# A change to a kernel

A Trainium2 kernel in raw Bass. Each change is traced through the code before it is run; then its result is given, and at the end why.

## The inputs

From the reference program:

~~~python
kernel_name = 'mk_lm_tower_d1_tok_ids4096_r4_dd9431'
~~~

The reference program's inputs, by name, type and shape:

~~~text
x: int32 [2, 2048]
L0_tok_W: float32 [1024, 4100]
L0_tok_b: float32 [1024]
L0_attn_w_qkv: float32 [1536, 1024]
L0_attn_b_qkv: float32 [1536]
L0_attn_w_o: float32 [1024, 1024]
L0_attn_b_o: float32 [1024]
L0_ffn_W_base: float32 [1024, 1024]
L0_ffn_b_base: float32 [1024]
L0_ffn_enc0: float32 [32, 1024]
L0_ffn_enc1: float32 [8, 1024]
L0_ffn_coefs0: float32 [3, 1024, 32]
L0_ffn_coefs1: float32 [3, 1024, 8]
L0_ffn_mask0: bool [3, 1024, 32]
L0_ffn_mask1: bool [3, 1024, 8]
~~~

## The kernel

This version passes the check below. Parts that the changes do not touch are left out, as marked.

~~~python
from contextlib import ExitStack
import numpy as np
import concourse.bass as bass
from concourse import mybir
P = 128
F32 = mybir.dt.float32
F32R = mybir.dt.float32r
BF16 = mybir.dt.bfloat16
I32 = mybir.dt.int32
U8 = mybir.dt.uint8
ALU = mybir.AluOpType
ACT = mybir.ActivationFunctionType
AX = mybir.AxisListType.X
BATCH, SEQ, D, VOCAB, ORDER = 2, 2048, 1024, 1024, 4
HEADS, KV_HEADS, HD = 32, 8, 32
GROUP = HEADS // KV_HEADS
Q_DIM, KV_DIM = HEADS * HD, KV_HEADS * HD
QKV_DIM = Q_DIM + 2 * KV_DIM
EPS = 1e-5
R0, R1, E = 32, 8, 3
R = R0 + R1
SCALING = 16.0 / 32.0
DC = D // P
TOKENS = BATCH * SEQ
CT = 512
CHUNKS = TOKENS // CT
TPC = CT // P
QK_TILES = (Q_DIM + KV_DIM) // P
Q_TILES = Q_DIM // P
TILES = TOKENS // P
W_SLOTS = 4
# ... lines 32 to 37 stand in the diff
MASKED = -1e30
K_ROWS, M_ROW = 96, 96
class Steps:
    def __init__(self, eng, sem, base):
        self.eng, self.sem, self.at = eng, sem, base
    def do(self, ins):
        self.at = self.at + 1
        ins.then_inc(self.sem, 1)
        self.eng.wait_ge(self.sem, self.at)
def pass_waits(eng, passed):
    eng.sem_inc(passed, 1)
def part_a(nc, x_ctx, tables, tok_b, w_qkv_t, b_qk, b_v, rope, h_dram, q_hi, q_lo, k_hi, k_lo, v_dram, ident_in):
    with ExitStack() as ctx:
        sb = lambda n, s, d: ctx.enter_context(nc.sbuf_tensor(n, s, d))
        sem = lambda n: ctx.enter_context(nc.semaphore(n))
        w_hi = sb("w_hi", [P, DC, QKV_DIM], F32R)
        w_lo = sb("w_lo", [P, DC, QKV_DIM], F32R)
        x_hi = sb("x_hi", [P, DC, CT], F32R)
        x_lo = sb("x_lo", [P, DC, CT], F32R)
        hbuf = sb("hbuf", [P, TPC, D], F32)
        xn = sb("xn", [P, TPC, D], F32)
        tab = sb("tab", [P, 2, CT], F32)
        rotation = sb("rotation", [P, 6, CT], F32)
        qf, qsw, qrot = (rotation[:, 2 * k:2 * k + 2, :] for k in range(3))
        rot_hi = sb("rot_hi", [P, 2, CT], F32R)
        rot_lo = sb("rot_lo", [P, 2, CT], F32R)
        vt = sb("vt", [P, V_SLOTS, KV_HEADS, HD], F32)
        tokb = sb("tokb", [P, D], F32)
        bqk = sb("bqk", [P, QK_TILES], F32)
        bv = sb("bv", [P, KV_DIM], F32)
        ident = sb("ident", [P, P], F32)
        idx_all = sb("idx_all", [P, CHUNKS, TPC * ORDER], I32)
        idx = sb("idx", [P, TPC * ORDER], I32)
        stats = sb("stats", [P, 2, 6], F32)
        mv = sb("mv", [P, 2], F32)
        var = sb("var", [P, 1], F32)
        std = sb("std", [P, 1], F32)
        rstd = sb("rstd", [P, 2], F32)
        shift = sb("shift", [P, 2], F32)
        w_in = [buf[:, s * QKV_DIM:(s + 1) * QKV_DIM]
                for buf in (xn[:].rearrange("p t d -> p (t d)"), rotation[:].rearrange("p s t -> p (s t)"))
                for s in range(W_SLOTS // 2)]
        tr_ps = ctx.enter_context(nc.psum_tensor("tr_ps", [P, 2, DC, P], F32))
        qk_ps = ctx.enter_context(nc.psum_tensor("qk_ps", [P, 2, CT], F32))
        v_ps = ctx.enter_context(nc.psum_tensor("v_ps", [P, 2, 512], F32))
        consts = sem("consts")
        w_loaded = [sem(f"w_loaded{s}") for s in range(W_SLOTS)]
        w_hi_done, w_lo_done = sem("w_hi_done"), sem("w_lo_done")
# ... lines 86 to 89 left out
        norm_ready, xn_ready, tr_ready = sem("norm_ready"), sem("xn_ready"), sem("tr_ready")
        x_hi_done, x_lo_done = sem("x_hi_done"), sem("x_lo_done")
# ... lines 92 to 96 left out
        dve_passed, pool_passed = sem("dve_passed"), sem("pool_passed")
        v_ready, v_done = sem("v_ready"), sem("v_done")
        v_stored = [sem(f"v_stored{s}") for s in range(V_SLOTS)]
        EMPTY = 16
        AHEAD = 2
        block = ctx.enter_context(nc.Block())
        @block.sync
        def _(sp):
            sp.dma_start(idx_all[:], x_ctx).then_inc(idx_loaded, 16)
            sp.dma_start(ident[:], ident_in).then_inc(consts, 16)
            sp.dma_start(tokb[:], tok_b.rearrange("(a d) -> a d", a=1).broadcast_to([P, D])).then_inc(consts, 16)
            sp.dma_start(bqk[:], b_qk).then_inc(consts, 16)
            sp.dma_start(bv[:], b_v.rearrange("(a d) -> a d", a=1).broadcast_to([P, KV_DIM])).then_inc(consts, 16)
            for c in range(DC):
                if c >= W_SLOTS:
                    sp.wait_ge(w_lo_done, c - W_SLOTS + 1)
                sp.dma_start(w_in[c % W_SLOTS], w_qkv_t[c * P:(c + 1) * P, :]).then_inc(w_loaded[c % W_SLOTS], 16)
            sp.dma_start(tab[:], rope[0]).then_inc(tab_loaded, 16)
            def store_h(m, t):
                sp.wait_ge(h_ready, m * TPC + t + 1)
                sp.dma_start(h_dram[bass.ds(m * CT + t * P, P), :], hbuf[:, t, :]).then_inc(h_stored, 16)
            def store_rotated(n, f):
                sp.wait_ge(rlo_done, n * QK_TILES + f + 1)
                hi, lo, row = (q_hi, q_lo, f * P) if f < Q_TILES else (k_hi, k_lo, (f - Q_TILES) * P)
                at = (slice(None), bass.ds((n % QC) * CT, CT))
                for dst, src in ((hi, rot_hi), (lo, rot_lo)):
                    dst_rows = dst[bass.ds((n // QC) * (Q_DIM if f < Q_TILES else KV_DIM) + row, P), :]
                    sp.dma_start(dst_rows[at], src[:, f % 2, :].bitcast(F32)).then_inc(rot_stored[f % 2], 16)
            def chunk(n, last):
                for f in range(QK_TILES):
                    if not last and f in NORM_BEHIND:
                        store_h(n + 1, NORM_BEHIND.index(f))
                    store_rotated(n, f)
                if not last:
                    sp.wait_ge(rot_done, (n + 1) * QK_TILES + AHEAD)
                    sp.dma_start(tab[:], rope[n + 1]).then_inc(tab_loaded, 16)
                for t in range(TPC):
                    sp.wait_ge(v_done, n * TPC + t + 1 + AHEAD)
                    to = v_dram[bass.ds((n // QC) * KV_HEADS, KV_HEADS), :, bass.ds((n % QC) * TPC + t, 1), :]
# ... lines 136 to 139 left out
            with sp.Fori(0, CHUNKS - 1) as n:
                chunk(n, False)
            chunk(CHUNKS - 1, True)
            sp.wait_ge(h_stored, 16 * TILES)
            for s in range(2):
                sp.wait_ge(rot_stored[s], EMPTY + 16 * CHUNKS * QK_TILES)
            for s in range(V_SLOTS):
                sp.wait_ge(v_stored[s], EMPTY + 16 * CHUNKS * TPC // V_SLOTS)
        @block.gpsimd
        def _(pool):
            pool.wait_ge(idx_loaded, 16)
            def gather(m, first):
                nc.gpsimd.tensor_copy(idx[:], idx_all[:, m, :] if first else
                                      idx_all[:, bass.ds(m, 1), :].rearrange("p a k -> p (a k)")
                                      ).then_inc(idx_copied, 1)
                pool.wait_ge(idx_copied, m + 1)
                if not first:
                    pool.wait_ge(h_stored, 16 * TPC * m)
                for k in range(ORDER):
                    for t in range(TPC):
                        if k == 0 and not first:
                            pool.wait_ge(xn_ready, m * TPC - TPC + t + 1)
# ... lines 162 to 165 left out
                        nc.gpsimd.indirect_dma_start(
                            hbuf[:, t, :], None, tables[k],
                            bass.IndirectOffsetOnAxis(ap=idx[:, j:j + 1], axis=0),
                            compute_op=ALU.bypass if k == 0 else ALU.add).then_inc(gathered[t], 16)
# ... lines 170 to 172 left out
            with pool.Fori(1, CHUNKS) as m:
                gather(m, False)
        @block.scalar
        def _(act):
            act.sem_inc(qf_done, AHEAD)
            for s in range(2):
                act.sem_inc(rot_stored[s], EMPTY)
            for s in range(V_SLOTS):
                act.sem_inc(v_stored[s], EMPTY)
            for c in range(DC):
                act.wait_ge(w_loaded[c % W_SLOTS], 16 * (c // W_SLOTS + 1))
                nc.scalar.copy(w_hi[:, c, :], w_in[c % W_SLOTS]).then_inc(w_hi_done, 1)
            act.wait_ge(consts, 64)
# ... lines 186 to 188 left out
            def normalise(m, t):
# ... lines 190 to 192 left out
                nc.scalar.activation(xn[:, t, :], hbuf[:, t, :], ACT.Identity, scale=rstd[:, t % 2:t % 2 + 1],
                                     bias=shift[:, t % 2:t % 2 + 1]).then_inc(xn_ready, 1)
            def x_high(m, t):
# ... lines 196 to 198 left out
                nc.scalar.copy(x_hi[:, :, t * P:(t + 1) * P], tr_ps[:, t % 2]).then_inc(x_hi_done, 1)
# ... lines 200 to 204 left out
            def rot_high(n, f):
                act.wait_ge(rot_done, n * QK_TILES + f + 1 + AHEAD)
                act.wait_ge(rot_stored[f % 2], EMPTY + 32 * (n * (QK_TILES // 2) + f // 2))
                nc.scalar.copy(rot_hi[:, f % 2, :], qrot[:, f % 2, :]).then_inc(rhi_done, 1)
            def chunk(n, last):
                for f in range(QK_TILES):
# ... lines 211 to 213 left out
                    if not last and f - 1 in NORM_BEHIND:
                        normalise(n + 1, NORM_BEHIND.index(f - 1))
                    if not last and f in NORM_BEHIND:
                        deviation(n + 1, NORM_BEHIND.index(f))
                for t in range(TPC):
                    if not last:
# ... lines 220 to 227 left out
            with act.Fori(0, CHUNKS - 1) as n:
# ... lines 229 to 231 left out
        def _(dve):
            dve.sem_inc(rot_done, AHEAD)
            dve.sem_inc(v_done, AHEAD)
            for c in range(DC):
                dve.wait_ge(w_hi_done, c + 1)
                nc.vector.tensor_tensor(w_lo[:, c, :], w_in[c % W_SLOTS], w_hi[:, c, :].bitcast(F32),
                                        ALU.subtract).then_inc(w_lo_done, 1)
            dve.wait_ge(consts, 64)
            LN_STEPS, ROT_STEPS = 4, 3
            def layer_norm(m, t):
                at = m * TPC + t
                step = Steps(dve, ln_step, at * LN_STEPS)
                h = hbuf[:, t, :]
                dve.wait_ge(gathered[t], 16 * ORDER * (m + 1))
                nc.vector.tensor_tensor(h, h, tokb[:], ALU.add).then_inc(h_ready, 1)
# ... lines 247 to 249 left out
                pass_waits(dve, dve_passed)
                step.do(nc.vector.bn_aggr(mv[:], stats[:].rearrange("p a s -> p (a s)")))
                nc.vector.tensor_scalar(var[:], mv[:, 1:2], EPS, None, ALU.add).then_inc(var_ready, 1)
                dve.wait_ge(std_ready, at + 1)
                if not (isinstance(m, int) and m == 0 and t < 2):
                    dve.wait_ge(xn_ready, at - 1)
                step.do(nc.vector.reciprocal(rstd[:, t % 2:t % 2 + 1], std[:]))
                nc.vector.tensor_scalar(shift[:, t % 2:t % 2 + 1], mv[:, 0:1], rstd[:, t % 2:t % 2 + 1], -1.0,
                                               ALU.mult, ALU.mult).then_inc(norm_ready, 1)
                dve.wait_ge(norm_ready, at + 1)
            def x_low(m, t):
                dve.wait_ge(x_hi_done, m * TPC + t + 1)
                sl = slice(t * P, (t + 1) * P)
                nc.vector.tensor_tensor(x_lo[:, :, sl], tr_ps[:, t % 2], x_hi[:, :, sl].bitcast(F32),
                                        ALU.subtract).then_inc(x_lo_done, 1)
            swap = [i ^ 1 for i in range(32)]
            def rotate(n, f):
                at = n * QK_TILES + f
                step = Steps(dve, rot_step, at * ROT_STEPS)
# ... lines 269 to 272 left out
                pass_waits(dve, dve_passed)
# ... lines 274 to 276 left out
                nc.vector.tensor_tensor(qrot[:, s, :], qrot[:, s, :], qsw[:, s, :], ALU.add).then_inc(rot_done, 1)
            def rot_low(n, f):
                dve.wait_ge(rhi_done, n * QK_TILES + f + 1)
                nc.vector.tensor_tensor(rot_lo[:, f % 2, :], qrot[:, f % 2, :], rot_hi[:, f % 2, :].bitcast(F32),
                                        ALU.subtract).then_inc(rlo_done, 1)
            def values(n, t):
                dve.wait_ge(v_ready, n * TPC + t + 1)
                dve.wait_ge(v_stored[t], EMPTY + 16 * n)
                by_head = lambda a: a.rearrange("p (h w) -> p h w", w=HD)
# ... lines 286 to 308 left out
        def _(pe):
            pe.wait_ge(consts, 64)
            pe.wait_ge(w_lo_done, DC)
            def transpose(m, t):
                at = m * TPC + t
                pe.wait_ge(xn_ready, at + 1)
                if not (isinstance(m, int) and m == 0 and t < 2):
                    pe.wait_ge(x_lo_done, at - 1)
                for c in range(DC):
                    mm = nc.tensor.transpose(tr_ps[:, t % 2, c, :], xn[:, t, c * P:(c + 1) * P], ident[:])
                mm.then_inc(tr_ready, 1)
            def chunk(n, last):
                pe.wait_ge(x_lo_done, (n + 1) * TPC)
                for f in range(QK_TILES):
                    pe.wait_ge(qf_done, n * QK_TILES + f + 1)
                    for c in range(DC):
                        w = (w_hi[:, c, f * P:(f + 1) * P], w_lo[:, c, f * P:(f + 1) * P])
                        x = (x_hi[:, c, :], x_lo[:, c, :])
                        for k, (a, b) in enumerate(((0, 0), (0, 1), (1, 0))):
                            mm = nc.tensor.matmul(qk_ps[:, f % 2, :], w[a], x[b], start=(c == 0 and k == 0),
                                                  stop=(c == DC - 1 and k == 2))
                    mm.then_inc(qk_ready, 1)
# ... lines 331 to 333 left out
                for t in range(TPC):
                    pe.wait_ge(v_done, n * TPC + t + 1)
                    for c in range(DC):
                        w = (w_hi[:, c, Q_DIM + KV_DIM:], w_lo[:, c, Q_DIM + KV_DIM:])
                        x = (x_hi[:, c, t * P:(t + 1) * P], x_lo[:, c, t * P:(t + 1) * P])
                        for k, (a, b) in enumerate(((0, 0), (1, 0), (0, 1))):
                            mm = nc.tensor.matmul(v_ps[:, t % 2, 0:KV_DIM], x[b], w[a], start=(c == 0 and k == 0),
                                                  stop=(c == DC - 1 and k == 2))
                    mm.then_inc(v_ready, 1)
# ... lines 343 to 353 left out
QW = CT // 2
# ... lines 355 to 386 left out
def part_b(nc, q_hi, q_lo, k_hi, k_lo, v_dram, o_dram, den_dram, ident_in, mask_qk, mask_kq):
    with ExitStack() as ctx:
        sb = lambda n, s, d: ctx.enter_context(nc.sbuf_tensor(n, s, d))
        sem = lambda n: ctx.enter_context(nc.semaphore(n))
# ... lines 391 to 402 left out
        ident = sb("ident_b", [P, P], F32)
# ... lines 404 to 408 left out
        od_ps = ctx.enter_context(nc.psum_tensor("od_ps", [P, 2, QW], F32))
# ... lines 410 to 413 left out
        consts, consts_done, ones_done = sem("consts_b"), sem("consts_done"), sem("ones_done")
# ... lines 415 to 426 left out
        def _(sp):
            def load_q(g, c):
                for r, q in enumerate((q_hi, q_hi, q_lo)):
                    rows = q[g * P:(g + 1) * P, c * CT:(c + 1) * CT]
                    sp.dma_start(qs[c][r * HD:(r + 1) * HD].bitcast(F32), rows.rearrange("(h d) t -> d h t", d=HD)
                                 ).then_inc(q_loaded[c], 16)
            def load_k(dst, g, c, loaded):
                for r, k in enumerate((k_hi, k_lo, k_hi)):
                    sp.dma_start(dst[r * HD:(r + 1) * HD, c * CT:(c + 1) * CT].bitcast(F32),
                                 k[g * HD:(g + 1) * HD, c * CT:(c + 1) * CT]).then_inc(loaded[c], 16)
# ... lines 437 to 504 left out
            for j, a in enumerate((ident_in, mask_qk, mask_kq, mask_kq)):
                sp.dma_start(consts_in[:, j, :], a).then_inc(consts, 16)
            sp.dma_start(ident[:], ident_in).then_inc(consts, 16)
# ... lines 508 to 520 left out
        def _(pool):
            pool.wait_ge(consts, 80)
            nc.gpsimd.tensor_copy(masks[:], consts_in[:]).then_inc(consts_done, 1)
            def pair_sum(g, s):
# ... lines 525 to 530 left out
                nc.gpsimd.tensor_tensor(sums[:, n % SUM_SLOTS, :, lo:QW], a, b, ALU.add).then_inc(sum_done, 1)
# ... lines 532 to 535 left out
        def _(act):
            def exps(g, s, half):
# ... lines 538 to 542 left out
                nc.scalar.activation(probs[:, n % SLOTS, half, :, lo:QW], st_ps[:, half, :, lo:QW], ACT.Exp,
                                     scale=float(HD) ** -0.5).then_inc(exp_done, 1)
            def take(g, c):
# ... lines 546 to 548 left out
                nc.scalar.copy(od_sb[:, c % 2], od_ps[:]).then_inc(od_copied, 1)
            def group(g, first, last):
                for s in range(NS):
                    k = s - LAG - 1
                    if k % NS in LAST_OF and not (first and k < 0):
# ... lines 554 to 559 left out
        def _(dve):
# ... lines 561 to 573 left out
            def maxima_rows(g, n, c):
# ... lines 575 to 579 left out
                nc.vector.tensor_scalar(m_hi[:], mt_ps, -1.0, None, ALU.mult).then_inc(m_hi_done, 1)
                dve.wait_ge(m_hi_done, g * QC + c + 1)
                nc.vector.scalar_tensor_tensor(m_lo[:], mt_ps, -1.0, m_hi[:].bitcast(F32),
                                               ALU.mult, ALU.subtract).then_inc(max_done, 1)
# ... lines 584 to 589 left out
            def group(g, first, last):
                for s in range(NS):
                    for more, n in entries_in(s, first, last):
# ... lines 593 to 598 left out
        def _(pe):
            pe.wait_ge(consts_done, 1)
            pe.wait_ge(ones_done, 2)
            def row_scores(g, e, unit):
# ... lines 603 to 610 left out
                mm = nc.tensor.matmul(out, qs[c][0:K_ROWS, h, t * P:(t + 1) * P],
                                      k_max[0:K_ROWS, kc * CT:kc * CT + w], start=True, stop=not diagonal)
                if diagonal:
                    mm = nc.tensor.matmul(out[:, w - P:w], ident_m, mqk, start=False, stop=True)
                mm.then_inc(max_ready, 1)
            def turn(g, e, c):
                pe.wait_ge(max_all, g * QC + c + 1)
                nc.tensor.transpose(mx_ps[0:GROUP * TPC, e % MAX_BANKS, 0:P], mcol[:], ident[:]).then_inc(max_ready, 1)
            def give(g, n):
# ... lines 620 to 625 left out
                else:
                    turn(g, e, which)
            def scores(g, s, half):
# ... lines 629 to 638 left out
                for h in range(0, GROUP, 2):
                    out = st_ps[:, half, h:h + 2, :]
                    mm = nc.tensor.matmul(out[:, :, lo:QW], k_score[0:M_ROW + 2, kt * P:(kt + 1) * P],
                                          qs[c // 2][0:M_ROW + 2, h:h + 2, at + lo:at + QW], start=True,
                                          stop=not diagonal)
                    if diagonal:
                        mm = nc.tensor.matmul(out[:, :, lo:lo + P], ident_m, mkq, start=False, stop=True)
                mm.then_inc(st_ready, 1)
            def values(g, s):
# ... lines 648 to 653 left out
                for k in range(2):
                    lo = P if i == c and k == 1 else 0
                    for h in range(GROUP):
                        nc.tensor.matmul(od_ps[h * HD:(h + 1) * HD, 0, lo:QW], vs[:, 2 * i + k, :],
                                         probs[:, n % SLOTS, k, h, lo:QW], start=s in FIRST_OF and k == 0, stop=False)
            def denominators(g, s):
# ... lines 660 to 662 left out
                if lo:
                    for h in range(GROUP):
                        nc.tensor.matmul(od_ps[h * HD:(h + 1) * HD, 1, 0:lo], ones[:], probs[:, n % SLOTS, 0, h, 0:lo],
                                         start=False, stop=False)
                for h in range(GROUP):
                    mm = nc.tensor.matmul(od_ps[h * HD:(h + 1) * HD, 1, lo:QW], ones[:],
                                          sums[:, n % SUM_SLOTS, h, lo:QW], start=False, stop=s in LAST_OF)
                mm.then_inc(batch_done, 1)
            def batch(g, s):
                if s >= 0:
                    values(g, s)
                    denominators(g, s)
                elif g > 0:
                    values(g - 1, s + NS)
                    denominators(g - 1, s + NS)
            def group(g, first, last):
                for s in range(NS):
                    entries = entries_in(s, first, last)
                    ends = min(2, len(entries) // 2)
                    for more, n in entries[:ends]:
                        give(g + more, n)
                    scores(g, s, 0)
                    for more, n in entries[ends:len(entries) - ends]:
                        give(g + more, n)
                    scores(g, s, 1)
                    for more, n in entries[len(entries) - ends:]:
                        give(g + more, n)
                    batch(g, s - LAG)
            for k in range(FIRST_LEAD):
                for n in AT_STEP[k]:
                    give(0, n)
            groups(group)
            for s in range(NS - LAG, NS):
                pe.wait_ge(exp_done, 2 * ((GROUPS - 1) * NS + s + 1))
                batch(GROUPS - 1, s)
def part_c(nc, o_dram, den_dram, recip_dram, h_dram, w_o_t, b_o, w_base_t, b_base, enc, coefs, mask,
           fourier_t, ident_in, out):
# ... lines 700 to 906 stand in the diff
                st.do(nc.vector.bn_stats(stats[:, 1, :], h1[:, s, 512:1024]))
                pass_waits(dve, dve_passed)
                st.do(nc.vector.bn_aggr(mv[:], stats[:].rearrange("p a s -> p (a s)")))
# ... lines 910 to 978 stand in the diff
    h_dram = scratch("h_scratch", [TOKENS, D], F32)
    q_hi = scratch("q_hi_scratch", [BATCH * Q_DIM, SEQ], F32)
    q_lo = scratch("q_lo_scratch", [BATCH * Q_DIM, SEQ], F32)
    k_hi = scratch("k_hi_scratch", [BATCH * KV_DIM, SEQ], F32)
    k_lo = scratch("k_lo_scratch", [BATCH * KV_DIM, SEQ], F32)
    v_dram = scratch("v_scratch", [GROUPS, P, QT, HD], F32)
    o_dram = scratch("o_scratch", [BATCH * Q_DIM, SEQ], F32)
    den_dram = scratch("den_scratch", [ALL_HEADS, SEQ], F32)
    recip_dram = scratch("recip_scratch", [ALL_HEADS, SEQ], F32)
    part_a(nc, x_ctx, (t0, t1, t2, t3), tok_b, w_qkv_t, b_qk, b_v, rope, h_dram, q_hi, q_lo, k_hi, k_lo, v_dram, ident)
    part_b(nc, q_hi, q_lo, k_hi, k_lo, v_dram, o_dram, den_dram, ident, mask_qk, mask_kq)
    part_c(nc, o_dram, den_dram, recip_dram, h_dram, w_o_t, b_o, w_base_t, b_base, enc, coefs, mask,
           fourier_t, ident, out)
def rope_table():
    inv = (1.0 / np.float32(10000.0) ** (np.arange(0, HD, 2, dtype=np.float32) / np.float32(HD))).astype(np.float32)
    ang = np.arange(SEQ, dtype=np.float32)[:, None] * inv[None, :]
    cos, sin = np.cos(ang).T, np.sin(ang).T
    cos = np.repeat(cos, 2, axis=0)
    sin = np.stack([-sin, sin], axis=1).reshape(HD, SEQ)
    tab = np.tile(np.stack([cos, sin], axis=1), (P // HD, 1, 1))
    tab = tab.reshape(P, 2, QC, CT).transpose(2, 0, 1, 3)
    return np.ascontiguousarray(np.concatenate([tab] * BATCH)).astype(np.float32)
def fourier_matrix_t():
    n = D
    o = np.arange(n)
    rows = np.zeros((n, n))
    rows[0] = 1.0 / np.sqrt(n)
    f = np.arange(1, (n - 1) // 2 + 1)
    ang = 2.0 * np.pi * ((f[:, None] * o[None, :]) % n) / n
    rows[1:2 * len(f):2] = np.sqrt(2.0 / n) * np.cos(ang)
    rows[2:2 * len(f) + 1:2] = np.sqrt(2.0 / n) * np.sin(ang)
    rows[n - 1] = np.where(o % 2 == 0, 1.0, -1.0) / np.sqrt(n)
    return rows.astype(np.float32)
def kernel(**inputs):
# ... lines 1013 to 1016 left out
    ctx = [np.concatenate([np.full((BATCH, s), VOCAB, x.dtype), x[:, :SEQ - s]], axis=1) for s in (3, 2, 1, 0)]
    ctx = np.stack(ctx, axis=-1).reshape(CHUNKS, TPC, P, ORDER).transpose(2, 0, 1, 3).reshape(P, CHUNKS, TPC * ORDER)
# ... lines 1019 to 1021 left out
    arrays = {"x_ctx": ctx}
    arrays.update({f"tok_table{k}": tok[k] for k in range(ORDER)})
    arrays.update({
        "tok_b": a["L0_tok_b"],
        "w_qkv_t": a["L0_attn_w_qkv"].T,
        "b_qk": b_qkv[:Q_DIM + KV_DIM].reshape(QK_TILES, P).T,
        "b_v": b_qkv[Q_DIM + KV_DIM:],
        "w_o_t": a["L0_attn_w_o"].T,
        "b_o": a["L0_attn_b_o"],
        "w_base_t": a["L0_ffn_W_base"].T,
        "b_base": a["L0_ffn_b_base"],
        "enc": np.concatenate([a["L0_ffn_enc0"], a["L0_ffn_enc1"]], axis=0),
        "coefs": np.concatenate([a["L0_ffn_coefs0"], a["L0_ffn_coefs1"]], axis=2),
        "mask": np.concatenate([a["L0_ffn_mask0"], a["L0_ffn_mask1"]], axis=2),
        "rope": rope_table(),
        "fourier_t": fourier_matrix_t(),
        "ident": np.eye(P, dtype=np.float32),
# ... lines 1039 to 1047 left out
    args.append(nc.dram_tensor("out_dram", (TOKENS, D), F32, kind="ExternalOutput").ap())
    build(nc, *args)
    r = _run(nc, [maps], core_ids=[0])
    return r.results[0]["out_dram"].reshape(BATCH, SEQ, D)
~~~

## The check

Each version is built for the chip and then run in the instruction-level simulator with its race detector on. The run must end, and the outputs must be finite and agree with the reference within bounds. A version can fail by a data race, a semaphore race, a deadlock, NaN or inf, wrong values, a read of memory that it has not written, or a refusal by the build. The simulator fills memory that was never written with NaN and refuses most reads of bytes that still belong to an earlier tile.

## Change 1, to the kernel above

~~~diff
--- before.py
+++ after.py
@@ -32,6 +32,7 @@
 V_SLOTS = 4
 NORM_BEHIND = (3, 5, 7, 8)
 QT = SEQ // P
+H_SLOTS, F_SLOTS = 4, 4
 QC = SEQ // CT
 ALL_HEADS = BATCH * HEADS
 GROUPS = ALL_HEADS // GROUP
@@ -700,207 +701,141 @@
     with ExitStack() as ctx:
         sb = lambda n, s, d: ctx.enter_context(nc.sbuf_tensor(n, s, d))
         sem = lambda n: ctx.enter_context(nc.semaphore(n))
-        w_hi = sb("wc_hi", [P, 2, DC, D], F32R)
-        w_lo = sb("wc_lo", [P, 2, DC, D], F32R)
-        o_in = sb("o_in", [P, 2, 3, DC, P], F32)
-        a_f = sb("a_f", [P, DC, P], F32)
+        w = sb("wc", [P, 2, DC, D], F32)
+        o_in = sb("o_in", [P, 2, 2, DC, P], F32)
+        a_in = sb("a_in", [P, 2, DC, P], F32)
         h_in = sb("h_in", [P, 2, D], F32)
-        h1 = sb("h1", [P, 2, D], F32)
-        xn = sb("xn_c", [P, D], F32)
-        a_hi, a_lo = sb("a_hi", [P, DC, P], F32R), sb("a_lo", [P, DC, P], F32R)
-        x_hi, x_lo = sb("xc_hi", [P, DC, P], F32R), sb("xc_lo", [P, DC, P], F32R)
+        h1 = sb("h1", [P, H_SLOTS, D], F32)
+        xn = sb("xn_c", [P, 2, D], F32)
+        xt = sb("xt", [P, 2, DC, P], F32)
         bo, bb = sb("bo", [P, D], F32), sb("bb", [P, D], F32)
         ident = sb("ident_c", [P, P], F32)
         stats, mv = sb("stats_c", [P, 2, 6], F32), sb("mv_c", [P, 2], F32)
         var, std, rstd = sb("var_c", [P, 1], F32), sb("std_c", [P, 1], F32), sb("rstd_c", [P, 1], F32)
+        den = sb("den", [P, BATCH, SEQ * HEADS // P], F32)
+        four = sb("four", [P, F_SLOTS, D], F32)
+        enc_sb, tw = sb("enc_sb", [R, D], F32), sb("tw", [R, D], F32)
+        cf, mkf = sb("cf", [P, DC, E, R], F32), sb("mkf", [P, DC, E, R], F32)
         mk8 = sb("mk8", [P, DC, E, R], U8)
-        four = [o_in[:, 0, k].rearrange("p c t -> p (c t)") for k in range(3)]
-        w_in = [h1[:, 0, :], h1[:, 1, :], h_in[:, 1, :]]
-        enc_sb = o_in[0:R, 1, 0].rearrange("p c t -> p (c t)")
-        tw = o_in[0:R, 1, 1].rearrange("p c t -> p (c t)")
-        by_expert = lambda a: a.rearrange("p (c e r) -> p c e r", e=E, r=R)
-        cf = by_expert(h_in[:, 0, 0:DC * E * R])
-        mkf = by_expert(o_in[:, 1, 2].rearrange("p c t -> p (c t)")[:, 0:DC * E * R])
-        wr = xn[:, 0:DC * R].rearrange("p (c r) -> p c r", r=R)
-        den = a_f[:].rearrange("p c t -> p (c t)")
-        halves = lambda a: a.rearrange("h (a t) -> (h a) t", a=2)
+        wr = sb("wr", [P, DC, R], F32)
         t2_ps = ctx.enter_context(nc.psum_tensor("t2_ps", [P, DC, P], F32))
         o_ps = ctx.enter_context(nc.psum_tensor("oc_ps", [P, D], F32))
         f_ps = ctx.enter_context(nc.psum_tensor("f_ps", [P, D], F32))
-        delta_ps = (f_ps[:], t2_ps[:].rearrange("p c t -> p (c t)"))
-        consts, coefs_in, four_in = sem("consts_c"), sem("coefs_in"), [sem(f"four_in{s}") for s in range(3)]
-        den_loaded, den_inverted, recip_stored = sem("den_loaded"), sem("den_inverted"), sem("recip_stored")
-        w_loaded = [sem(f"wc_loaded{s}") for s in range(3)]
+        p_ps = ctx.enter_context(nc.psum_tensor("p_ps", [P, D], F32))
+        delta_ps = (p_ps, f_ps)
+        consts, coefs_in = sem("consts_c"), sem("coefs_in")
+        four_in, w_loaded = [sem(f"four_in{k}") for k in range(F_SLOTS)], [sem(f"wc_loaded{c}") for c in range(DC)]
+        base_loaded = [sem(f"base_loaded{c}") for c in range(DC)]
+        den_loaded, den_inverted = [sem(f"den_loaded{b}") for b in range(BATCH)], sem("den_inverted")
+        recip_stored = [sem(f"recip_stored{b}") for b in range(BATCH)]
         prep, tw_ps_done, tw_done = sem("prep"), sem("tw_ps_done"), sem("tw_done")
         delta_ready, wsum_done = sem("delta_ready"), sem("wsum_done")
-        w_hi_done, w_lo_done = sem("wc_hi_done"), sem("wc_lo_done")
-        o_loaded = [sem(f"o_loaded{s}") for s in range(2)]
-        h_loaded = [sem(f"h_loaded{s}") for s in range(2)]
-        a_ready = sem("a_ready")
-        a_hi_done, a_lo_done = sem("a_hi_done"), sem("a_lo_done")
-        hb_done, o_ready, h1_done, h1b_done = sem("hb_done"), sem("o_ready"), sem("h1_done"), sem("h1b_done")
+        o_loaded, h_loaded = [sem(f"o_loaded{s}") for s in range(2)], [sem(f"h_loaded{s}") for s in range(2)]
+        a_ready, o_ready, hb_done, h1_done = sem("a_ready"), sem("o_ready"), sem("hb_done"), sem("h1_done")
         ln_step, var_ready, std_ready = sem("ln_step_c"), sem("var_ready_c"), sem("std_ready_c")
-        xn_ready, t2_ready = sem("xn_ready_c"), sem("t2_ready")
-        x_hi_done, x_lo_done, f_ready = sem("xc_hi_done"), sem("xc_lo_done"), sem("f_ready")
-        out_done, dve_passed = sem("out_done"), sem("dve_passed_c")
-        out_stored = [sem(f"out_stored{s}") for s in range(2)]
-        EMPTY = 16
-        ONE = 1
-        NW = 2 * DC
+        xn_ready, h1b_done, t2_ready, xt_done = sem("xn_ready_c"), sem("h1b_done"), sem("t2_ready"), sem("xt_done")
+        f_ready, out_done = sem("f_ready"), sem("out_done")
+        out_stored = [sem(f"out_stored{s}") for s in range(H_SLOTS)]
+        dve_passed = sem("dve_passed_c")
         O_LOAD = 16 * (1 + P // HD)
         block = ctx.enter_context(nc.Block())
-        def tiles(eng, tile):
-            tile(0, 0, True, False)
-            with eng.Fori(0, TILES // 2 - 1) as i:
-                for k in range(2):
-                    tile(2 * i + 1 + k, 1 - k, False, False)
-            tile(TILES - 1, 1, False, True)
-        def loads_of(t, s):
-            return (t - s) // 2 + 1
+        halves = lambda a, b: a[b * HEADS:(b + 1) * HEADS].rearrange("h (a t) -> (h a) t", a=P // HEADS)
         @block.sync
         def _(sp):
+            def load_o(t):
+                b, s, cols = t // QT, t % 2, slice((t % QT) * P, (t % QT + 1) * P)
+                part = o_dram[b * Q_DIM:(b + 1) * Q_DIM, cols]
+                sp.dma_start(o_in[:, s, 0], part.rearrange("(c p) t -> p c t", p=P)).then_inc(o_loaded[s], 16)
+                by_head = recip_dram[b * HEADS:(b + 1) * HEADS, cols].rearrange("(c j) t -> j c t", j=P // HD)
+                if t % QT == 0:
+                    sp.wait_ge(recip_stored[b], 16)
+                for j in range(P // HD):
+                    sp.dma_start(o_in[j * HD:(j + 1) * HD, s, 1], by_head[j:j + 1].broadcast_to([HD, DC, P])
+                                 ).then_inc(o_loaded[s], 16)
+            def load_h(t):
+                sp.dma_start(h_in[:, t % 2, :], h_dram[t * P:(t + 1) * P, :]).then_inc(h_loaded[t % 2], 16)
+            def load_four(c):
+                if c >= F_SLOTS:
+                    sp.wait_ge(tw_ps_done, c - F_SLOTS + 1)
+                sp.dma_start(four[:, c % F_SLOTS, :], fourier_t[c * P:(c + 1) * P, :]).then_inc(four_in[c % F_SLOTS], 16)
+            for b in range(BATCH):
+                sp.dma_start(den[:, b, :], halves(den_dram, b)).then_inc(den_loaded[b], 16)
+            for c in range(DC // 2):
+                sp.dma_start(w[:, 0, c, :], w_o_t[c * P:(c + 1) * P, :]).then_inc(w_loaded[c], 16)
+            for b in range(BATCH):
+                sp.wait_ge(den_inverted, b + 1)
+                sp.dma_start(halves(recip_dram, b), den[:, b, :]).then_inc(recip_stored[b], 16)
+            for c in range(DC // 2, DC):
+                sp.dma_start(w[:, 0, c, :], w_o_t[c * P:(c + 1) * P, :]).then_inc(w_loaded[c], 16)
+            for t in range(2):
+                load_o(t)
+                load_h(t)
             for e in range(E):
-                for dst, src in ((cf, coefs), (mk8[:], mask)):
+                for dst, src in ((cf, coefs), (mk8, mask)):
                     sp.dma_start(dst[:, :, e], src[e].rearrange("(c p) r -> p c r", p=P)).then_inc(coefs_in, 16)
-            def load_four(c):
-                if c >= 3:
-                    sp.wait_ge(tw_ps_done, c - 2)
-                sp.dma_start(four[c % 3], fourier_t[c * P:(c + 1) * P, :]).then_inc(four_in[c % 3], 16)
-            def load_w(n):
-                if n >= 3:
-                    sp.wait_ge(w_lo_done, n - 2)
-                sp.dma_start(w_in[n % 3], (w_o_t, w_base_t)[n // DC][n % DC * P:(n % DC + 1) * P, :]
-                             ).then_inc(w_loaded[n % 3], 16)
-            load_four(0)
-            sp.dma_start(den, halves(den_dram)).then_inc(den_loaded, 16)
-            load_four(1)
-            for n in range(2):
-                load_w(n)
-            load_four(2)
-            sp.dma_start(enc_sb, enc).then_inc(consts, 16)
             sp.dma_start(ident[:], ident_in).then_inc(consts, 16)
             for dst, b in ((bo, b_o), (bb, b_base)):
                 sp.dma_start(dst[:], b.rearrange("(a d) -> a d", a=1).broadcast_to([P, D])).then_inc(consts, 16)
-            for c in range(3, DC):
+            sp.dma_start(enc_sb[:], enc).then_inc(consts, 16)
+            for c in range(F_SLOTS):
                 load_four(c)
-                load_w(c - 1)
-            sp.wait_ge(den_inverted, 1)
-            sp.dma_start(halves(recip_dram), den).then_inc(recip_stored, 16)
-            load_w(DC - 1)
-            def load_h(t, s):
-                sp.dma_start(h_in[:, s, :], h_dram[bass.ds(t * P, P), :]).then_inc(h_loaded[s], 16)
-            def load_o(t, s):
-                part = o_dram[bass.ds((t // QT) * Q_DIM, Q_DIM), bass.ds((t % QT) * P, P)]
-                sp.dma_start(o_in[:, s, 0], part.rearrange("(c p) t -> p c t", p=P)).then_inc(o_loaded[s], 16)
-                part = recip_dram[bass.ds((t // QT) * HEADS, HEADS), bass.ds((t % QT) * P, P)]
-                by_head = part.rearrange("(c j) t -> j c t", j=P // HD)
-                for j in range(P // HD):
-                    sp.dma_start(o_in[j * HD:(j + 1) * HD, s, 2], by_head[j:j + 1].broadcast_to([HD, DC, P])
-                                 ).then_inc(o_loaded[s], 16)
-            sp.wait_ge(tw_ps_done, DC)
-            sp.wait_ge(recip_stored, 16)
-            load_o(0, 0)
-            load_h(0, 0)
-            for n in range(DC, NW):
-                load_w(n)
-            sp.wait_ge(delta_ready, DC)
-            load_o(1, 1)
-            sp.wait_ge(w_lo_done, NW)
-            load_h(1, 1)
-            def tile(t, s, first, last):
-                if not last:
+            for c in range(DC):
+                sp.dma_start(w[:, 1, c, :], w_base_t[c * P:(c + 1) * P, :]).then_inc(base_loaded[c], 16)
+                if c + F_SLOTS < DC:
+                    load_four(c + F_SLOTS)
+            for t in range(TILES):
+                if t + 2 < TILES:
                     sp.wait_ge(a_ready, t + 1)
-                    load_o(t + 2, s)
+                    load_o(t + 2)
                     sp.wait_ge(h1_done, t + 1)
-                    load_h(t + 2, s)
-                sp.wait_ge(out_done, t + 1 + ONE)
-                sp.dma_start(out[bass.ds(t * P, P), :], h1[:, s, :]).then_inc(out_stored[s], 16)
-            with sp.Fori(0, TILES // 2 - 1) as i:
-                for s in range(2):
-                    tile(2 * i + s, s, False, False)
-            for s in range(2):
-                tile(TILES - 2 + s, s, False, True)
-            for s in range(2):
-                sp.wait_ge(out_stored[s], EMPTY + 16 * TILES // 2)
+                    load_h(t + 2)
+                if t >= 2:
+                    sp.wait_ge(out_done, t - 1)
+                    sp.dma_start(out[(t - 2) * P:(t - 1) * P, :], h1[:, (t - 2) % H_SLOTS, :]
+                                 ).then_inc(out_stored[(t - 2) % H_SLOTS], 16)
+            for t in range(TILES - 2, TILES):
+                sp.wait_ge(out_done, t + 1)
+                sp.dma_start(out[t * P:(t + 1) * P, :], h1[:, t % H_SLOTS, :]).then_inc(out_stored[t % H_SLOTS], 16)
+            for s in range(H_SLOTS):
+                sp.wait_ge(out_stored[s], 16 * TILES // H_SLOTS)
         @block.gpsimd
         def _(pool):
             pool.wait_ge(consts, 64)
-            def tile(t, s, first, last):
-                pool.wait_ge(h_loaded[s], 16 * loads_of(t, s))
-                nc.gpsimd.tensor_tensor(h_in[:, s, :], h_in[:, s, :], bo[:], ALU.add).then_inc(hb_done, 1)
+            for t in range(TILES):
+                pool.wait_ge(h_loaded[t % 2], 16 * (t // 2 + 1))
+                nc.gpsimd.tensor_tensor(h_in[:, t % 2, :], h_in[:, t % 2, :], bo[:], ALU.add).then_inc(hb_done, 1)
                 pool.wait_ge(xn_ready, t + 1)
-                nc.gpsimd.tensor_tensor(h1[:, s, :], h1[:, s, :], bb[:], ALU.add).then_inc(h1b_done, 1)
-            tiles(pool, tile)
+                nc.gpsimd.tensor_tensor(h1[:, t % H_SLOTS, :], h1[:, t % H_SLOTS, :], bb[:], ALU.add
+                                        ).then_inc(h1b_done, 1)
         @block.scalar
         def _(act):
-            for s in range(2):
-                act.sem_inc(out_stored[s], EMPTY)
-            for c in range(NW):
-                l, k = c // DC, c % DC
-                if l == 0:
-                    act.wait_ge(w_loaded[c % 3], 16 * (c // 3 + 1))
-                else:
-                    act.wait_ge(wsum_done, k + 1)
-                nc.scalar.copy(w_hi[:, l, k, :], w_in[c % 3]).then_inc(w_hi_done, 1)
-            def a_high(t, first):
-                act.wait_ge(a_ready, t + 1)
-                if not first:
-                    act.wait_ge(o_ready, t)
-                nc.scalar.copy(a_hi[:], a_f[:]).then_inc(a_hi_done, 1)
-            def tile(t, s, first, last):
+            def turned(t):
+                act.wait_ge(t2_ready, t + 1)
+                if t >= 2:
+                    act.wait_ge(f_ready, t - 1)
+                nc.scalar.copy(xt[:, t % 2], t2_ps[:]).then_inc(xt_done, 1)
+            for t in range(TILES):
+                if t >= 1:
+                    turned(t - 1)
                 act.wait_ge(var_ready, t + 1)
                 nc.scalar.activation(std[:], var[:], ACT.Sqrt).then_inc(std_ready, 1)
-                if not last:
-                    a_high(t + 1, False)
-                act.wait_ge(t2_ready, t + 1)
-                nc.scalar.copy(x_hi[:], t2_ps[:]).then_inc(x_hi_done, 1)
-            a_high(0, True)
-            tiles(act, tile)
+            turned(TILES - 1)
         @block.vector
         def _(dve):
-            dve.sem_inc(out_done, ONE)
-            dve.wait_ge(coefs_in, 16 * 2 * E)
-            step = Steps(dve, prep, 0)
-            step.do(nc.vector.tensor_copy(mkf, mk8[:]))
-            step.do(nc.vector.tensor_tensor(cf, cf, mkf, ALU.mult))
-            step.do(nc.vector.tensor_tensor(wr, cf[:, :, 0, :], cf[:, :, 1, :], ALU.add))
-            step.do(nc.vector.tensor_tensor(wr, wr, cf[:, :, 2, :], ALU.add))
-            dve.wait_ge(den_loaded, 16)
-            nc.vector.reciprocal(den, den).then_inc(den_inverted, 1)
-            def w_low(c):
-                dve.wait_ge(w_hi_done, c + 1)
-                nc.vector.tensor_tensor(w_lo[:, c // DC, c % DC, :], w_in[c % 3],
-                                        w_hi[:, c // DC, c % DC, :].bitcast(F32), ALU.subtract).then_inc(w_lo_done, 1)
-            for c in range(DC):
-                w_low(c)
-            dve.wait_ge(tw_ps_done, DC)
-            nc.vector.tensor_scalar(tw, o_ps[0:R, :], SCALING, None, ALU.mult).then_inc(tw_done, 1)
-            for c in range(DC + 1):
-                if c < DC:
-                    n = DC + c
-                    dve.wait_ge(w_loaded[n % 3], 16 * (n // 3 + 1))
-                    dve.wait_ge(delta_ready, c + 1)
-                    nc.vector.tensor_tensor(w_in[n % 3], w_in[n % 3], delta_ps[c % 2], ALU.add).then_inc(wsum_done, 1)
-                if c >= 1:
-                    w_low(DC + c - 1)
             LN_STEPS = 4
-            def attended(t, s, first):
-                dve.wait_ge(o_loaded[s], O_LOAD * loads_of(t, s))
-                if not first:
-                    dve.wait_ge(a_lo_done, t)
-                nc.vector.tensor_tensor(a_f[:], o_in[:, s, 0], o_in[:, s, 2], ALU.mult).then_inc(a_ready, 1)
-            def a_low(t):
-                dve.wait_ge(a_hi_done, t + 1)
-                nc.vector.tensor_tensor(a_lo[:], a_f[:], a_hi[:].bitcast(F32), ALU.subtract).then_inc(a_lo_done, 1)
-            def finish(t, s):
-                dve.wait_ge(f_ready, t + 1)
-                dve.wait_ge(h1b_done, t + 1)
-                nc.vector.tensor_tensor(h1[:, s, :], f_ps[:], h1[:, s, :], ALU.add).then_inc(out_done, 1)
-            def tile(t, s, first, last):
+            def attended(t):
+                dve.wait_ge(o_loaded[t % 2], O_LOAD * (t // 2 + 1))
+                if t >= 2:
+                    dve.wait_ge(o_ready, t - 1)
+                nc.vector.tensor_tensor(a_in[:, t % 2], o_in[:, t % 2, 0], o_in[:, t % 2, 1], ALU.mult
+                                        ).then_inc(a_ready, 1)
+            def normalised(t):
+                s = t % H_SLOTS
                 dve.wait_ge(o_ready, t + 1)
                 dve.wait_ge(hb_done, t + 1)
-                dve.wait_ge(out_stored[s], EMPTY + 16 * (loads_of(t, s) - 1))
-                nc.vector.tensor_tensor(h1[:, s, :], o_ps[:], h_in[:, s, :], ALU.add).then_inc(h1_done, 1)
+                if t >= H_SLOTS:
+                    dve.wait_ge(out_stored[s], 16 * (t // H_SLOTS))
+                nc.vector.tensor_tensor(h1[:, s, :], o_ps[:], h_in[:, t % 2, :], ALU.add).then_inc(h1_done, 1)
                 dve.wait_ge(h1_done, t + 1)
                 st = Steps(dve, ln_step, t * LN_STEPS)
                 st.do(nc.vector.bn_stats(stats[:, 0, :], h1[:, s, 0:512]))
@@ -910,69 +845,107 @@
                 nc.vector.tensor_scalar(var[:], mv[:, 1:2], EPS, None, ALU.add).then_inc(var_ready, 1)
                 dve.wait_ge(std_ready, t + 1)
                 st.do(nc.vector.reciprocal(rstd[:], std[:]))
-                if not first:
-                    dve.wait_ge(t2_ready, t)
-                nc.vector.tensor_scalar(xn[:], h1[:, s, :], mv[:, 0:1], rstd[:], ALU.subtract,
+                if t >= 2:
+                    dve.wait_ge(t2_ready, t - 1)
+                nc.vector.tensor_scalar(xn[:, t % 2, :], h1[:, s, :], mv[:, 0:1], rstd[:], ALU.subtract,
                                         ALU.mult).then_inc(xn_ready, 1)
-                if not last:
-                    attended(t + 1, 1 - s, False)
-                    a_low(t + 1)
-                if not first:
-                    finish(t - 1, 1 - s)
-                dve.wait_ge(x_hi_done, t + 1)
-                nc.vector.tensor_tensor(x_lo[:], t2_ps[:], x_hi[:].bitcast(F32), ALU.subtract).then_inc(x_lo_done, 1)
-            attended(0, 0, True)
-            a_low(0)
-            tiles(dve, tile)
-            finish(TILES - 1, 1)
+            def finished(t):
+                s = t % H_SLOTS
+                dve.wait_ge(f_ready, t + 1)
+                dve.wait_ge(h1b_done, t + 1)
+                nc.vector.tensor_tensor(h1[:, s, :], f_ps[:], h1[:, s, :], ALU.add).then_inc(out_done, 1)
+            for b in range(BATCH):
+                dve.wait_ge(den_loaded[b], 16)
+                nc.vector.reciprocal(den[:, b, :], den[:, b, :]).then_inc(den_inverted, 1)
+            for t in range(2):
+                attended(t)
+            dve.wait_ge(coefs_in, 16 * 2 * E)
+            step = Steps(dve, prep, 0)
+            step.do(nc.vector.tensor_copy(mkf[:], mk8[:]))
+            step.do(nc.vector.tensor_tensor(cf[:], cf[:], mkf[:], ALU.mult))
+            step.do(nc.vector.tensor_tensor(wr[:], cf[:, :, 0, :], cf[:, :, 1, :], ALU.add))
+            step.do(nc.vector.tensor_tensor(wr[:], wr[:], cf[:, :, 2, :], ALU.add))
+            def weights():
+                dve.wait_ge(tw_ps_done, DC)
+                nc.vector.tensor_scalar(tw[:], p_ps[0:R, :], SCALING, None, ALU.mult).then_inc(tw_done, 1)
+                for c in range(DC):
+                    dve.wait_ge(base_loaded[c], 16)
+                    dve.wait_ge(delta_ready, c + 1)
+                    nc.vector.tensor_tensor(w[:, 1, c, :], w[:, 1, c, :], delta_ps[c % 2][:], ALU.add
+                                            ).then_inc(wsum_done, 1)
+            for t in range(TILES):
+                normalised(t)
+                if t + 2 < TILES:
+                    attended(t + 2)
+                if t == 1:
+                    weights()
+                if t >= 2:
+                    finished(t - 2)
+            for t in range(TILES - 2, TILES):
+                finished(t)
         @block.tensor
         def _(pe):
-            pe.wait_ge(prep, 4)
-            for c in range(DC):
-                pe.wait_ge(four_in[c % 3], 16 * (c // 3 + 1))
-                for n in range(2):
-                    mm = nc.tensor.matmul(o_ps[0:R, n * 512:(n + 1) * 512], wr[:, c, :],
-                                          four[c % 3][:, n * 512:(n + 1) * 512], start=(c == 0), stop=(c == DC - 1))
-                mm.then_inc(tw_ps_done, 1)
-            pe.wait_ge(tw_done, 1)
+            def product(out_ps, x, l, first):
+                for c in range(DC):
+                    if first:
+                        pe.wait_ge(w_loaded[c], 16)
+                    for n in range(2):
+                        for j in range(P // HD):
+                            rows = slice(j * HD, (j + 1) * HD)
+                            mm = nc.tensor.matmul(out_ps[rows, n * 512:(n + 1) * 512], x[:, c, rows],
+                                                  w[:, l, c, n * 512:(n + 1) * 512], start=(c == 0), stop=(c == DC - 1))
+                return mm
+            def attention_out(t):
+                pe.wait_ge(a_ready, t + 1)
+                if t >= 1:
+                    pe.wait_ge(h1_done, t)
+                product(o_ps, a_in[:, t % 2], 0, t == 0).then_inc(o_ready, 1)
+            def turn(t):
+                pe.wait_ge(xn_ready, t + 1)
+                if t >= 1:
+                    pe.wait_ge(xt_done, t)
+                for c in range(DC):
+                    mm = nc.tensor.transpose(t2_ps[:, c, :], xn[:, t % 2, c * P:(c + 1) * P], ident[:])
+                mm.then_inc(t2_ready, 1)
+            def last_layer(t):
+                pe.wait_ge(xt_done, t + 1)
+                if t >= 1:
+                    pe.wait_ge(out_done, t)
+                if t == 0:
+                    pe.wait_ge(wsum_done, DC)
+                product(f_ps, xt[:, t % 2], 1, False).then_inc(f_ready, 1)
+            def fourier():
+                pe.wait_ge(prep, 4)
+                for c in range(DC):
+                    pe.wait_ge(four_in[c % F_SLOTS], 16 * (c // F_SLOTS + 1))
+                    for n in range(2):
+                        mm = nc.tensor.matmul(p_ps[0:R, n * 512:(n + 1) * 512], wr[:, c, :],
+                                              four[:, c % F_SLOTS, n * 512:(n + 1) * 512], start=(c == 0),
+                                              stop=(c == DC - 1))
+                    mm.then_inc(tw_ps_done, 1)
+            def deltas():
+                pe.wait_ge(tw_done, 1)
+                for c in range(DC):
+                    if c >= 2:
+                        pe.wait_ge(wsum_done, c - 1)
+                    for n in range(2):
+                        for j in range(P // HD):
+                            mm = nc.tensor.matmul(delta_ps[c % 2][j * HD:(j + 1) * HD, n * 512:(n + 1) * 512],
+                                                  enc_sb[:, c * P + j * HD:c * P + (j + 1) * HD],
+                                                  tw[:, n * 512:(n + 1) * 512], start=True, stop=True)
+                    mm.then_inc(delta_ready, 1)
+            attention_out(0)
             pe.wait_ge(consts, 64)
-            for c in range(DC):
-                if c >= 2:
-                    pe.wait_ge(wsum_done, c - 1)
-                for n in range(2):
-                    mm = nc.tensor.matmul(delta_ps[c % 2][:, n * 512:(n + 1) * 512], enc_sb[:, c * P:(c + 1) * P],
-                                          tw[:, n * 512:(n + 1) * 512], start=True, stop=True)
-                mm.then_inc(delta_ready, 1)
-            pe.wait_ge(w_lo_done, NW)
-            def turn_x(t, first):
-                pe.wait_ge(xn_ready, t + 1)
-                if not first:
-                    pe.wait_ge(x_lo_done, t)
-                for c in range(DC):
-                    mm = nc.tensor.transpose(t2_ps[:, c, :], xn[:, c * P:(c + 1) * P], ident[:])
-                mm.then_inc(t2_ready, 1)
-            def product(out_ps, x, l, done):
-                for c in range(DC):
-                    for k, (a, b) in enumerate(((0, 0), (0, 1), (1, 0))):
-                        for n in range(2):
-                            mm = nc.tensor.matmul(out_ps[:, n * 512:(n + 1) * 512], x[a][:, c, :],
-                                                  (w_hi, w_lo)[b][:, l, c, n * 512:(n + 1) * 512],
-                                                  start=(c == 0 and k == 0), stop=(c == DC - 1 and k == 2))
-                mm.then_inc(done, 1)
-            def last_layer(t):
-                pe.wait_ge(x_lo_done, t + 1)
-                pe.wait_ge(out_done, t + ONE)
-                product(f_ps, (x_hi, x_lo), 1, f_ready)
-            def tile(t, s, first, last):
-                pe.wait_ge(a_lo_done, t + 1)
-                if not first:
-                    pe.wait_ge(h1_done, t)
-                product(o_ps, (a_hi, a_lo), 0, o_ready)
-                if not first:
-                    last_layer(t - 1)
-                turn_x(t, first)
-            tiles(pe, tile)
-            last_layer(TILES - 1)
+            for t in range(1, TILES + 2):
+                if t < TILES:
+                    attention_out(t)
+                if t <= TILES:
+                    turn(t - 1)
+                if t == 1:
+                    fourier()
+                    deltas()
+                if t >= 2:
+                    last_layer(t - 2)
 def build(nc, x_ctx, t0, t1, t2, t3, tok_b, w_qkv_t, b_qk, b_v, w_o_t, b_o, w_base_t, b_base, enc, coefs, mask,
           rope, fourier_t, ident, mask_qk, mask_kq, out):
     scratch = lambda n, s, d: nc.dram_tensor(n, s, d, kind="Internal").ap()
~~~

### Trace

1. Inventory, in diff order.
   - Constants: `H_SLOTS, F_SLOTS = 4, 4` is added.
   - `part_c` buffers: the F32R hi/lo pairs become plain F32 `w`, `a_in`, `xt`. `h1` has 4 slots; `xn`, `a_in`, `xt` have 2. `den`, `four`, `enc_sb`, `tw`, `cf`, `mkf`, `wr` stop being aliases. `p_ps` is added.
   - Semaphores: per-chunk `w_loaded`, `base_loaded`; per-batch `den_loaded`, `recip_stored`; four `four_in` and four `out_stored`; `xt_done`. The seeds EMPTY and ONE go.
   - SP: new load order, tile loop unrolled. Pool: slots by `t % H_SLOTS`. ACT: `turned` lags by one tile.
   - DVE: `attended` leads by two, `weights()` sits at t = 1, `finished` lags by two.
   - PE: 32-column products, with `fourier` and `deltas` inside t = 1.

2. Space. SBUF bytes per partition: w 65536, o_in 16384, a_in 8192, h_in 8192, h1 16384, xn 8192, xt 8192, bo and bb 8192, ident 512, den 4096, four 16384, enc_sb and tw 8192, cf and mkf 7680, mk8 960, wr 1280, small 68. The sum is 178436, below about 208 KiB. PSUM is four tensors of 4096 B, which is 16 KiB, all eight banks exactly.

3. Shapes. `halves` takes 32 heads with a = 4 to [128, 512], and `den` has 2048*32/128 = 512 columns. O_LOAD is 16*(1+4) = 80, and `load_o` issues one plus four DMAs. `consts` receives ident, bo, bb, enc: 64. `coefs_in` receives 6 DMAs: 96, matching `16 * 2 * E`. These agree.

4. Do the 32-row products damage each other's accumulation? `start=(c == 0)` is issued for each n and j. The Trainium skill's PSUM page says the clear covers one bank and the quadrants written. Each (n, j) pair is its own bank and quadrant, so no group clears another. All four quadrants are written before `o_ready`. The increment sits on the last matmul, and the skill's TensorE page says matmuls complete in program order. Operands are F32 in SBUF with 512 fp32 outputs, one bank. This closes.

5. First trips, can they deadlock?
   - SP loads den and waits `den_inverted`; DVE does the reciprocals first, needing only `den_loaded`. Then `load_o(0)` and `(1)`, `load_h`, coefs, consts, four 0..3.
   - DVE does `attended(0)`, `attended(1)`, the four prep steps, then `normalised(0)`, needing `o_ready` 1 and `hb_done` 1.
   - PE `attention_out(0)` needs `a_ready` 1 and the eight `w_loaded`, all issued before. ACT at t = 0 does only the square root.
   - SP then stops at `load_four(4)`, wanting `tw_ps_done` 1, while DVE `attended(2)` wants a load placed after `load_four(7)`. Is this a cycle? PE `attention_out(1)` needs `a_ready` 2 and `h1_done` 1; `turn(0)` needs `xn_ready` 1; `fourier` needs `prep` 4 and slots 0..3. All of that precedes `attended(2)`, so `tw_ps_done` reaches 4 and SP goes on. No cycle.

6. `weights()` against `deltas()`. DVE at t = 1 first does `normalised(1)`: `o_ready` 2 comes before `fourier`, and `std_ready` 2 needs `turned(0)`, whose `t2_ready` 1 also precedes `fourier`. `attended(3)` needs SP trips 0 and 1, which need `a_ready` 2 and `h1_done` 2, both given. Then `tw_done` lets `deltas` start. For c = 2, `wsum_done` 1 means `p_ps` from c = 0 was read; c = 7 waits 6, the read of `f_ps` at c = 5. `last_layer(0)` waits `wsum_done` 8, so both `f_ps` and `w[:, 1]` are settled.

7. Middle trip, t = 10.
   - DVE `normalised(10)` waits `o_ready` 11, `hb_done` 11 and `out_stored[2]` 32, the stores of tiles 2 and 6. SP stores tile 6 in its trip 8, needing `out_done` 7, made by `finished(6)` in DVE trip 8. It is earlier.
   - `std_ready` 11 needs ACT `turned(9)`: `t2_ready` 10 and `f_ready` 8. PE trip 10 does `attention_out(10)` (`a_ready` 11, from DVE trip 8; `h1_done` 10) then `turn(9)` (`xt_done` 9). `f_ready` 8 is `last_layer(7)`, PE trip 9.
   - `finished(8)` needs `f_ready` 9, PE trip 10, whose `last_layer(8)` waits `out_done` 8, from DVE trip 9. No cycle.

8. Slot reuse. `xn` at t waits `t2_ready` t-1, so the turn of t-2 is complete. `xt` at t waits `f_ready` t-1, the last layer of t-2. `a_in` at t waits `o_ready` t-1. `t2_ps` waits `xt_done` t; `o_ps` waits `h1_done` t; `f_ps` waits `out_done` t. `o_in` reload waits `a_ready`, and `h_in` reload waits `h1_done`. Each is the last reader of the earlier content.

9. The old `x_hi_done` wait on DVE is gone; it ordered the `xn` instruction's reads of `mv` and `rstd` against their next writes. Can `bn_aggr(t+1)` overwrite `mv` under `xn(t)`? DVE first waits `hb_done` t+2. Pool issues that add only after `pool.wait_ge(xn_ready, t + 1)`, so `xn(t)` has completed. `var` is protected by `std_ready`, `std` by the awaited reciprocal step. The transitive order holds.

10. `h1` between engines: Pool adds `bb` after `xn_ready` t+1, which follows the awaited statistics. `finished` waits `h1b_done`, the store waits `out_done`, and tile t+4 waits the store. Pool touches no PSUM.

11. Semaphores. Could two loads in flight fill one wait? `load_four(4)` follows `tw_ps_done` 1, after PE consumed `four_in[0]`. `load_o(t+2)` follows `a_ready`, after the earlier 80. `load_h(t+2)` follows `h1_done`, through `hb_done`. Each `w_loaded` and `base_loaded` has one DMA. A new store on `out_stored[s]` follows a DVE wait for the previous one. `coefs_in` and `consts` wait for totals.

12. First reads. `recip_dram` is read for b = 0 after `recip_stored[0]`; batch 1 first appears at t = 16, which waits `recip_stored[1]`. `ident` and `enc_sb` are read after `pe.wait_ge(consts, 64)`. `tw` reads `p_ps[0:40]`, which `fourier` wrote. LN steps are two `bn_stats`, `bn_aggr` and the reciprocal, four per tile, matching LN_STEPS.

13. Last trips. SP trip 31 stores tile 29, then the tail stores 30 and 31, each slot ending at 16*8 = 128. PE t = 32 runs `turn(31)` and `last_layer(30)`; t = 33 runs `last_layer(31)`. ACT ends with `turned(31)`, needing `f_ready` 30 from PE t = 31. DVE ends with `finished(30)` and `(31)`. Everything drains.

14. Values. Plain F32 products replace the three-term split; the two weight products, bias and residual are unchanged in meaning. The riskiest access is the next tile's write of `mv`/`rstd`, closed by Pool's `xn_ready` wait ahead of `hb_done`. Remaining doubt lies in build checks of column-tiled F32 matmuls, on which the Trainium skill gives the start-partition rule, and that rule is met. The forecast is a pass.

Verdict before the run: it passes the check (chance of passing: 88 in 100).

### Result

The version passed the check.

## Why change 1 passed

A near version failed with a data race:

~~~text
PsumBankConflict: PSUM bank conflict (core 0): PE WRITE(f_ps) and the earlier DVE READ(f_ps) both use PSUM bank 4, partitions 0-31, and nothing orders them: the earlier instruction is DVE instruction #3483 and engine PE is only synchronized with DVE instructions through #3481.
Prior Instruction I-33988 : DVE TensorTensor wait:S[delta_ready]>=8 out=[dt.float32@wc_set+15360:[[16384, 128], [1, 1024]]] in=[dt.float32@wc_set+15360:[[16384, 128], [1, 1024]], dt.float32@f_ps_set:[[1024, 128], [1, 1024]]] op=AluOpType.add  update:S[wsum_done]++1
[cut]
~~~

From that version to this one:

~~~diff
--- before.py
+++ after.py
@@ -888,8 +888,6 @@
             def product(out_ps, x, l, first):
                 for c in range(DC):
-                    if first and l == 0:
+                    if first:
                         pe.wait_ge(w_loaded[c], 16)
-                    if first and l == 1:
-                        pe.wait_ge(wsum_done, c + 1)
                     for n in range(2):
                         for j in range(P // HD):
@@ -914,5 +912,7 @@
                 if t >= 1:
                     pe.wait_ge(out_done, t)
-                product(f_ps, xt[:, t % 2], 1, t == 0).then_inc(f_ready, 1)
+                if t == 0:
+                    pe.wait_ge(wsum_done, DC)
+                product(f_ps, xt[:, t % 2], 1, False).then_inc(f_ready, 1)
             def fourier():
                 pe.wait_ge(prep, 4)
~~~

The easiest place to break is the reuse of `f_ps`. `delta_ps = (p_ps, f_ps)` lends it to the weight sum, so the odd chunks 1, 3, 5 and 7 pass through it before the last layer's product starts. In `deltas()` the highest wait is `pe.wait_ge(wsum_done, c - 1)` at c = 7, which is 6. That covers the reads up to chunk 5 only. DVE's read of chunk 7 is the eighth increment. The line that covers it is `pe.wait_ge(wsum_done, DC)` in `last_layer(0)`.

The near version waited `wsum_done, c + 1` per weight chunk instead. That protects `w[:, 1, c]`, but each product chunk writes all of `f_ps`. At c = 0 the wait of 1 added nothing to the 6. The message shows this: the DVE add waits `S[delta_ready]>=8`, so it is chunk 7, reading `f_ps`. It is instruction #3483, while PE is synchronized through #3481, which is likely chunk 5.

The message supplies the rule that a PE write and a DVE read of one bank and partitions need an order. The PSUM page says the same of bank × quadrant. The old kernel had `pe.wait_ge(w_lo_done, NW)` there. The remaining slot waits in the tile loops hold when recounted.

On a chip. No chip run of this version is shown, and a pass in the simulator leaves that open.

The trace in hindsight. Step 6 decided it: it counted `wsum_done` 6 at c = 7 as the read of chunk 5, then 8 in `last_layer(0)`, exactly the gap of the near version. Step 14 nevertheless named `mv`/`rstd` as the riskiest access.

One detail in step 6 is false: "attended(3) needs SP trips 0 and 1, which need `a_ready` 2 and `h1_done` 2". From SP, `attended(3)` needs only `load_o(3)`, which follows `a_ready` 2 and `h1_done` 1; `h1_done` 2 gates `load_h(3)`. The conclusion stands.

The pass settles the doubt in step 14 about build checks of column-tiled F32 matmuls, for the build and simulator only.

To carry over. When a PSUM tensor is lent to a setup phase, check that its next writer waits for the setup's last read of that tensor; a wait counted per weight chunk protects the weights, not a bank that every chunk writes.
